# A change to a kernel

A Trainium2 kernel in raw Bass. Each change is traced through the code before it is run; then its result is given, and at the end why.

## The kernel

This version passes the check below. Parts that the changes do not touch are left out, as marked.

~~~python
from contextlib import ExitStack
import concourse.bass as bass
from concourse import mybir
F32 = mybir.dt.float32
I32 = mybir.dt.int32
ALU = mybir.AluOpType
ACT = mybir.ActivationFunctionType
AX_X = mybir.AxisListType.X
P = 128
G = 4
ROW = G * P
NEG_BIG = -2.0 ** 126
# ... lines 13 to 15 left out
def ds(start, size):
    return bass.ds(start, size)
def wait(eng, sem, value):
    if not (isinstance(value, int) and value <= 0):
        eng.wait_ge(sem, value)
class Chain:
    def __init__(self, eng, sem, per, first=0):
        self.eng, self.sem, self.per, self.first = eng, sem, per, first
        self.base, self.n = first, 0
    def body(self, number):
        self.base, self.n = self.first + number * self.per, 0
# ... lines 27 to 29 left out
    def wait(self, n=None):
        self.eng.wait_ge(self.sem, self.base + (self.n if n is None else n))
def gnn_program(nc, x, src, dst, edge_attr_2, edge_attr_32, node_vec1, node_vec1_n2,
                spline_w, root_w, att_w, bias, gine_eps, gine_w1, gine_b1, gine_w2, gine_b2, out):
    N, D = x.shape
    E = src.shape[0]
    K = 5
    LAST = gine_eps.shape[0] - 1
    assert P % D == 0 and spline_w.shape[0] == K * K
    B = P // D
    COLS = -(-N // P)
    NT = COLS * P
    LASTP = N - (P - 1) * COLS
    HEAD = 112
    STEP = 3 * B
    CH = 4 * STEP
    CHUNKS = COLS // CH
    TAIL = COLS - CHUNKS * CH
    assert CHUNKS % 2 == 0 and 0 < TAIL < CH
    HALF = CHUNKS // 2
    STEPS = [list(range(0, CH, STEP)), list(range(0, TAIL, STEP))]
    NSTEP = CHUNKS * len(STEPS[0]) + len(STEPS[1])
    SLOT_USES = (HALF + 1, HALF)
    MAIN = E // P
    REST = E - MAIN * P
    TILES = -(-(MAIN + 1) // (2 * G)) * 2 * G
# ... lines 56 to 60 left out
    AW = D + 1
# ... lines 62 to 66 left out
    with ExitStack() as ctx:
        def sb(name, shape, dt=F32):
            return ctx.enter_context(nc.sbuf_tensor(name, shape, dt))
        def sem(name):
            return ctx.enter_context(nc.semaphore(name))
        def pair(name):
            return [sem(name + "_0"), sem(name + "_1")]
        xs = sb("xs", [P, COLS, D])
# ... lines 75 to 82 left out
        hat = [sb("hat0", [P, TILES, K]), sb("hat1", [P, TILES, K])]
        ident = sb("ident", [P, P])
# ... lines 85 to 87 left out
        root = sb("root", [P, P + B])
# ... lines 89 to 93 left out
        w1 = sb("w1", [P, P])
        w2 = sb("w2", [P, P])
        b1 = sb("b1", [P, 1])
        b2 = sb("b2", [P, 1])
# ... lines 98 to 106 stand in the diff
        first_at = [sb(f"first_at{k}", [P, G], I32) for k in range(2)]
        key_at = [sb(f"key_at{k}", [P, G]) for k in range(2)]
        st = [sb(f"st{k}", [P, G, SW]) for k in range(2)]
        st_new = [sb(f"st_new{k}", [P, G, SW]) for k in range(2)]
        msg = [sb(f"msg{k}", [P, G, D]) for k in range(2)]
        val = [sb(f"val{k}", [P, G, AW]) for k in range(2)]
        tmax = [sb(f"tmax{k}", [P, 2, G]) for k in range(2)]
        expo = [sb(f"expo{k}", [P, 2, G]) for k in range(2)]
# ... lines 115 to 121 stand in the diff
            if start is not None:
                at[0] = start
            n = 1
            for s in shape:
                n *= s
            v = arena[:, at[0]:at[0] + n]
            at[0] += n
            assert at[0] <= ARENA
            if len(shape) == 2:
                v = v.rearrange("p (a b) -> p a b", a=shape[0])
            if len(shape) == 3:
                v = v.rearrange("p (a b c) -> p a b c", a=shape[0], b=shape[1])
            return v
# ... lines 135 to 137 left out
        z = cut([G, K, D])
        ty = cut([G, K, D])
        zt_a = cut([ROW])
        zt_b = cut([ROW])
        lw = cut([G, D])
        ZERO = 1048
# ... lines 144 to 158 stand in the diff
        zeroed = sem("zeroed")
        x_in = pair("x_in")
        turned, turned_sb, mixed, unmixed = sem("turned"), sem("turned_sb"), sem("mixed"), sem("unmixed")
        rooted = sem("rooted")
        init_stored = pair("init_stored")
        e0 = sem("e0_steps")
        rows_at, keys_at, dst_rows_at = sem("rows_at"), sem("keys_at"), sem("dst_rows_at")
        x_got, st_got = pair("x_got"), pair("st_got")
        z_ready, z_turned, z_turned_sb, y_ready = sem("z_ready"), sem("z_turned"), sem("z_turned_sb"), sem("y_ready")
        y_used, t_ready, t_row, max_ready = sem("y_used"), sem("t_ready"), sem("t_row"), sem("max_ready")
        key_row, apart_ready, same_ready = sem("key_row"), sem("apart_ready"), sem("same_ready")
        expo_in, expo_out, val_ready, sum_ready, st_ready = (sem("expo_in"), sem("expo_out"), sem("val_ready"),
                                                             sem("sum_ready"), sem("st_ready"))
        first_ready = sem("first_ready")
        st_sent = pair("st_sent")
        ge = [None] + [sem(f"e{l}_steps") for l in (1, 2, 3)]
        g_rows_at, g_keys_at, g_firsts_at = sem("g_rows_at"), sem("g_keys_at"), sem("g_firsts_at")
        g_got, attr_in = pair("g_got"), pair("attr_in")
        g_key_row, g_same, g_sent_in, g_relu, g_sum, g_sum_sb = (sem("g_key_row"), sem("g_same"), sem("g_sent_in"),
                                                                 sem("g_relu"), sem("g_sum"), sem("g_sum_sb"))
        agg_sent = pair("agg_sent")
        n_steps = [sem(f"n{l}_steps") for l in range(4)]
        n_in = pair("n_in")
        n_expo_in, n_expo_out, n_share, n_scaled = sem("n_expo_in"), sem("n_expo_out"), sem("n_share"), sem("n_scaled")
        n_y, n_centred, n_squared, n_rstd, n_done = (sem("n_y"), sem("n_centred"), sem("n_squared"), sem("n_rstd"),
                                                     sem("n_done"))
        n_var, n_std = sem("n_var"), sem("n_std")
        n_weighted = sem("n_weighted")
        m_h, m_turned, m_turned_sb, m_hid, m_hid_sb, m_out, m_out_sb, m_back, m_back_used = (
            sem("m_h"), sem("m_turned"), sem("m_turned_sb"), sem("m_hid"), sem("m_hid_sb"), sem("m_out"),
            sem("m_out_sb"), sem("m_back"), sem("m_back_used"))
# ... lines 190 to 201 left out
        def sizes(n, c):
            w = min(STEP, n - c) * D
            assert w % P == 0 or w < P
            return min(P, w), -(-w // P) * P
        def cols(i, s):
            return (2 * i + s) * CH
        def chunks(eng, body):
            body(0, 0, CH)
            body(0, 1, CH)
            with eng.Fori(1, HALF - 1) as i:
                body(i, 0, CH)
                body(i, 1, CH)
# ... lines 214 to 219 stand in the diff
            with eng.Fori(1, NG // 2 - 1) as i:
                body(i, 0)
                body(i, 1)
            body(NG // 2 - 1, 0)
            body(NG // 2 - 1, 1)
# ... lines 225 to 240 left out
        def loaded(l, i, s):
            if l == 0:
                return 32 * (i + 1)
            return 32 * SLOT_USES[s] + 16 * ((l - 1) * SLOT_USES[s] + i + 1)
# ... lines 245 to 251 left out
        def in_layer(l, i, s):
            return l * (CHUNKS + 1) + 2 * i + s
# ... lines 254 to 259 left out
        def _(sp):
# ... lines 261 to 277 left out
            for i in range(K):
                to = w_a[i * D:(i + 1) * D, :, :] if i < B else w_b[:, :, :]
# ... lines 280 to 284 left out
            def load_x(i, s, n):
# ... lines 286 to 289 left out
                to = y[s].rearrange("p c w -> p (c w)")
# ... lines 291 to 293 left out
                if have:
                    sp.dma_start(to[P - 1:P, 0:have * D], x_last[:, ds(c, have * D)]).then_inc(x_in[s], 16)
            def store_init(i, s, n):
                sp.wait_ge(rooted, 2 * i + s + 1)
                c = cols(i, s) * SW
                for t in range(2):
                    sp.dma_start(table(state[t], SW)[:, ds(c, n * SW)],
                                 node_in[s][0][:, 0:n, :].rearrange("p c w -> p (c w)")).then_inc(init_stored[s], 16)
                    if n == TAIL:
                        sp.dma_start(state[t][NT:RT, :].rearrange("(p c) w -> p (c w)", p=P),
                                     node_in[s][0][:, 0:G, :].rearrange("p c w -> p (c w)")).then_inc(init_stored[s], 16)
# ... lines 305 to 309 left out
            with sp.Fori(1, HALF - 1) as i:
                load_and_store(i, 0, CH)
                load_and_store(i, 1, CH)
            load_and_store(HALF - 1, 0, CH)
            load_and_store(HALF - 1, 1, CH)
# ... lines 315 to 323 stand in the diff
                piece = max(n for n in range(1, ZERO + 1) if per % n == 0)
                sp.dma_start(t.rearrange("(p c) w -> p (c w)", p=P).rearrange("p (a b) -> p a b", b=piece),
                             zeros[:, 0:piece].unsqueeze(1).to_broadcast([P, per // piece, piece])).then_inc(zeroed, 16)
            def load_attr(i, k):
                wait(sp, g_relu, 2 * i + k - 1)
                if isinstance(i, int) and (2 * i + k + 1) * G > MAIN:
                    left = MAIN - (2 * i + k) * G
                    sp.dma_start(attr[k][:, 0:left, :], edge_attr_32[0:MAIN * P, :].rearrange(
                        "(p t) w -> p t w", p=P)[:, MAIN - left:MAIN, :]).then_inc(attr_in[k], 16)
                    sp.dma_start(attr[k][0:REST, left, :], edge_attr_32[MAIN * P:E, :]).then_inc(attr_in[k], 16)
                    return
                sp.dma_start(attr[k][:, :, :].rearrange("p t w -> p (t w)"),
                             edge_attr_32[0:MAIN * P, :].rearrange("(p t) w -> p (t w)", p=P)[
# ... lines 337 to 343 stand in the diff
                            sp.dma_start(node_in[s][t][:, 0:n, :].rearrange("p c w -> p (c w)"),
                                         table(state[t], SW)[:, ds(c, n * SW)]).then_inc(n_in[s], 16)
                    else:
                        w = AW if l == 1 else D
                        sp.dma_start(node_in[s][0].rearrange("p c w -> p (c w)")[:, 0:n * w],
                                     table(agg[l], w)[:, ds(cols(i, s) * w, n * w)]).then_inc(n_in[s], 16)
                return body
            def store_nodes(l, i, s, n):
                c = cols(i, s) * D
                if l == 2:
                    sp.wait_ge(n_weighted, 2 * i + s + 1)
                    sp.dma_start(table(xt[3], D)[:, ds(c, n * D)],
                                 node_in[s][1].rearrange("p c w -> p (c w)")[:, 0:n * D]).then_inc(x_stored[s], 16)
                    return
                sp.wait_ge(n_done, in_layer(l, i, s) + 1)
                if l < 3:
                    sp.dma_start(table(xt[l + 1], D)[:, ds(c, n * D)], xs_flat[:, ds(c, n * D)]).then_inc(x_stored[s], 16)
                else:
                    sp.dma_start(out_head[:, ds(c, n * D)], xs_flat[0:HEAD, ds(c, n * D)]).then_inc(out_stored[s], 16)
                    sp.dma_start(out_mid[:, ds(c, n * D)], xs_flat[HEAD:P - 1, ds(c, n * D)]).then_inc(out_stored[s], 16)
            def nodes(l):
# ... lines 365 to 367 left out
                with sp.Fori(1, HALF) as i:
                    for s in range(2):
                        load(i, s, CH)
                        store_nodes(l, i - 1, s, CH)
                load(HALF, 0, TAIL)
                store_nodes(l, HALF - 1, 0, CH)
                store_nodes(l, HALF - 1, 1, CH)
# ... lines 375 to 380 stand in the diff
                nodes(l)
            sp.dma_start(out_last, xs_flat[P - 1:P, 0:LASTP * D]).then_inc(last_stored, 16)
            for s in range(2):
# ... lines 384 to 386 left out
        def _(pool):
# ... lines 388 to 422 left out
                pool.wait_ge(dst_rows_at, k + 1)
                gather_x(k)
            after_initial(pool)
# ... lines 426 to 457 stand in the diff
                    pool.wait_ge(g_rows_at, (l - 1) * NG + 2 * i + k + 1)
                    gather(xg[k], xt[l], src_at[k], g_got[k])
                def body(i, k):
                    g = (l - 1) * NG + 2 * i + k
                    pool.wait_ge(g_sum_sb, g + 1)
                    pool.wait_ge(g_firsts_at, g + 1)
                    wait(pool, agg_sent[1 - k], 16 * G * ((l - 1) * (NG // 2) + i + k))
                    scatter(agg[l], first_at[k], sums[k][:, :, 0:AW if l == 1 else D], agg_sent[k], compute_op=ALU.add)
                    if not is_last(i, k, 2):
                        get(i + 1, k)
# ... lines 468 to 471 left out
                get(0, 1)
                groups(pool, body)
            for l in (1, 2, 3):
# ... lines 475 to 492 stand in the diff
            def stage_keys(i, k, key, done):
                copy(key_at[k][:, :], key[:, ds((2 * i + k) * G, G)]).then_inc(done, 1)
            def stage_src(i, k, done):
                copy(src_at[k][:, :], src_row[:, ds((2 * i + k) * G, G)]).then_inc(done, 1)
# ... lines 497 to 501 left out
            def ahead0(i, k):
# ... lines 503 to 506 left out
                copy(zt_b[0:D, :], psum[0:D, 3, :]).then_inc(z_turned_sb, 1)
            def same0(i, k):
# ... lines 509 to 511 left out
                for a in range(G):
                    last = nc.scalar.activation(same[k][:, a, 0:(a + 1) * P], apart[:, a, 0:(a + 1) * P],
                                                ACT.Identity, bias=one[:, 0:1], scale=-1.0 / NEG_BIG)
                last.then_inc(same_ready, 1)
# ... lines 516 to 530 left out
                    same0(i + k, 1 - k)
            after_initial(act)
            ahead0(0, 0)
# ... lines 534 to 569 stand in the diff
                def prepare(i, k):
                    stage_src(i, k, g_rows_at)
                    stage_keys(i, k, dst_key, g_keys_at)
                def body(i, k):
                    g = (l - 1) * NG + 2 * i + k
                    act.wait_ge(g_got[k], 16 * G * ((l - 1) * (NG // 2) + i + 1))
                    if not is_last(i, k, 2):
                        act.wait_ge(g_key_row, g + 1)
                        act.wait_ge(g_same, g + 1)
                        prepare(i + 1, k)
                    if l == 1:
                        act.wait_ge(g_sent_in, g + 1)
                        wait(act, g_sum, g - 1)
                        nc.scalar.activation(val[k][:, :, 0:D], xg[k][:, :, :], ACT.Relu).then_inc(g_relu, 1)
                    wait(act, agg_sent[k], 16 * G * ((l - 1) * (NG // 2) + i))
                    if l > 1:
                        copy(first_at[k][:, :], dst_first[:, ds((2 * i + k) * G, G)]).then_inc(g_firsts_at, 1)
                    act.wait_ge(g_sum, g + 1)
                    w = AW if l == 1 else D
                    copy(sums[k][:, :, 0:w], bank(6 + k, G * w).rearrange("p (t w) -> p t w", w=w)).then_inc(g_sum_sb, 1)
# ... lines 590 to 595 left out
                after_edges(act, l)
                nodes(l)
        @block.tensor
# ... lines 599 to 622 stand in the diff
                                               ident[:, :])
                return last
            def turn0(i, k):
# ... lines 626 to 631 left out
                for t in range(G):
                    nc.tensor.transpose(psum[:, 2, t * P:(t + 1) * P],
                                        z[:, t, 0:B, :].rearrange("p k d -> p (k d)"), ident[:, :])
                    last = nc.tensor.transpose(psum[0:D, 3, t * P:(t + 1) * P], z[:, t, B, :], ident[:, :])
                last.then_inc(z_turned, 1)
            def spline0(i, k):
# ... lines 638 to 640 left out
                for t in range(G):
# ... lines 642 to 644 left out
                    last = nc.tensor.matmul(o, zt_b[0:D, t * P:(t + 1) * P],
# ... lines 646 to 652 left out
            def sum_shared(k, v, w, done):
                for a in range(G):
                    for b in range(a, G):
                        last = nc.tensor.matmul(psum[:, 6 + k, a * w:(a + 1) * w], same[k][:, b, a * P:(a + 1) * P],
# ... lines 657 to 675 left out
            def edges(l):
# ... lines 677 to 681 left out
                def body(i, k):
                    g = (l - 1) * NG + 2 * i + k
                    if not is_last(i, k, 1):
                        prepare(i + k, 1 - k)
                    pe.wait_ge(g_same, g + 1)
                    if l == 1:
                        pe.wait_ge(g_relu, g + 1)
                    else:
                        pe.wait_ge(g_got[k], 16 * G * ((l - 1) * (NG // 2) + i + 1))
                    wait(pe, g_sum_sb, g - 1)
                    sum_shared(k, val[k] if l == 1 else xg[k], AW if l == 1 else D, g_sum)
# ... lines 693 to 729 stand in the diff
            begin = Chain(dve, setup_steps, 0)
            def link(ins):
                begin.step(ins)
                begin.wait()
            v.memset(src_row[:, MAIN:TILES], -1)
# ... lines 735 to 742 stand in the diff
            for row, key in ((src_row, src_key), (dst_row, dst_key)):
                v.tensor_copy(key[:, :], row[:, :])
# ... lines 745 to 757 left out
            dve.wait_ge(consts_in, 16 * (5 * B + K + 4))
# ... lines 759 to 761 left out
            link(v.tensor_tensor(root[:, 0:P], root[:, 0:P], ident[:, :], ALU.add))
            link(v.tensor_scalar(eps1[:, :], eps1[:, :], 1.0, None, ALU.add))
            for s in range(2):
                link(v.memset(node_in[s][0], 0.0))
                link(v.memset(node_in[s][0][:, :, 1], NEG_BIG))
# ... lines 767 to 778 stand in the diff
                        bias_b[:, :].unsqueeze(1).unsqueeze(1).to_broadcast([P, nb, per, D]), ALU.add)
                    v.tensor_copy(node_in[s][0][:, c:c + w, 0].rearrange("p (b a) -> p b a", b=nb),
                                  o[:, :, P:P + per]).then_inc(unmixed, 1)
                dve.wait_ge(unmixed, step + 1)
# ... lines 783 to 802 left out
            def count_earlier(k):
                for a in range(G):
                    w = (a + 1) * P
                    at = a * (a + 1) // 2 * P
                    last = v.tensor_tensor_reduce(out=junk[:, at:at + w], in0=same[k][:, a, 0:w],
# ... lines 808 to 817 left out
            def apart0(i, k):
# ... lines 819 to 821 left out
                for a in range(G):
                    last = v.tensor_scalar(apart[:, a, :], bank(0), key_at[k][:, a:a + 1], NEG_BIG,
# ... lines 824 to 828 left out
            def message0(i, k):
# ... lines 830 to 832 left out
                for b in range(2):
                    last = v.tensor_tensor(
# ... lines 835 to 848 left out
            def max0(i, k):
                for a in range(G):
                    last = v.tensor_tensor_reduce(out=apart[:, a, :], in0=apart[:, a, :], in1=bank(1), scale=1.0,
# ... lines 852 to 854 left out
            def body0(i, k):
# ... lines 856 to 888 left out
                v.tensor_tensor(st_new[k][:, :, 2:SW], st_new[k][:, :, 2:SW],
                                bank(6 + k, G * AW).rearrange("p (t w) -> p t w", w=AW), ALU.add).then_inc(st_ready, 1)
# ... lines 891 to 902 left out
            max0(0, 0)
            c.first, c.per = c.n, E0_STEPS
# ... lines 905 to 922 stand in the diff
                        v.tensor_tensor(sm(0), a[:, :, 1], sm(2), ALU.subtract)
                        v.tensor_tensor(sm(1), b[:, :, 1], sm(2), ALU.subtract).then_inc(n_expo_in, 1)
                        dve.wait_ge(n_expo_out, 2 * i + s + 1)
                        v.tensor_tensor(sm(5), a[:, :, 2 + D], sm(0), ALU.mult)
                        c.step(v.tensor_tensor(sm(6), b[:, :, 2 + D], sm(1), ALU.mult))
# ... lines 928 to 932 left out
                        c.step(v.reciprocal(sm(2), sm(2)))
                        c.wait()
                        v.tensor_tensor(sm(3), sm(1), sm(2), ALU.mult).then_inc(n_share, 1)
                        c.step(v.tensor_tensor(sm(4), sm(0), sm(2), ALU.mult))
# ... lines 937 to 982 stand in the diff
                nonlocal c
                c = Chain(dve, ge[l], 2)
                def body(i, k):
                    c.body(2 * i + k)
                    g = (l - 1) * NG + 2 * i + k
                    dve.wait_ge(g_key_row, g + 1)
                    wait(dve, g_sum, g - 1)
                    for a in range(G):
                        w = (a + 1) * P
                        last = v.tensor_scalar(same[k][:, a, 0:w], bank(k)[:, 0:w], key_at[k][:, a:a + 1], None,
                                               ALU.is_equal)
                    last.then_inc(g_same, 1)
                    if l == 1:
                        dve.wait_ge(attr_in[k], attr_loaded(i, k))
                        dve.wait_ge(g_got[k], 16 * G * (i + 1))
                        v.tensor_tensor(xg[k][:, :, :], xg[k][:, :, :], attr[k][:, :, :], ALU.add).then_inc(g_sent_in, 1)
                        dve.wait_ge(g_same, g + 1)
                        count_earlier(k)
                        c.wait()
                        wait(dve, agg_sent[k], 16 * G * i)
                        cs = ds((2 * i + k) * G, G)
                        first_edges(k, dst_rel[:, cs], [first_at[k][:, :], dst_first[:, cs]], g_firsts_at)
# ... lines 1005 to 1036 left out
~~~

## The check

Each version is built for the chip and then run in the instruction-level simulator with its race detector on. The run must end, and the outputs must be finite and agree with the reference within bounds. A version can fail by a data race, a semaphore race, a deadlock, NaN or inf, wrong values, a read of memory that it has not written, or a refusal by the build. The simulator fills memory that was never written with NaN and refuses most reads of bytes that still belong to an earlier tile.

## Change 1, to the kernel above

~~~diff
--- before.py
+++ after.py
@@ -98,9 +98,9 @@
         eps1 = sb("eps1", [P, 1])
         one = sb("one", [P, 1])
         ln_eps = sb("ln_eps", [P, 1])
-        cj = sb("cj", [P, COLS])
-        ci = sb("ci", [P, COLS])
-        deg = hat[0][:, :, :].rearrange("p t k -> p (t k)")[:, 0:COLS]
+        cj = hat[0][:, :, :].rearrange("p t k -> p (t k)")[:, 0:COLS]
+        deg = hat[0][:, :, :].rearrange("p t k -> p (t k)")[:, COLS:2 * COLS]
+        ci = hat[1][:, :, :].rearrange("p t k -> p (t k)")[:, 0:COLS]
         xg = [sb(f"xg{k}", [P, G, D]) for k in range(2)]
         src_at = [sb(f"src_at{k}", [P, G], I32) for k in range(2)]
         dst_at = [sb(f"dst_at{k}", [P, G], I32) for k in range(2)]
@@ -115,7 +115,7 @@
         count = [sb(f"count{k}", [P, G]) for k in range(2)]
         attr = [sb(f"attr{k}", [P, G, D]) for k in range(2)]
         sums = [sb(f"sums{k}", [P, G, AW]) for k in range(2)]
-        ARENA = 13952
+        ARENA = 15168
         arena = sb("arena", [P, ARENA])
         at = [0]
         def cut(shape, start=None):
@@ -144,15 +144,14 @@
         zeros = cut([ZERO], ARENA - ZERO)
         node_in = [[cut([CH, SW], 0), cut([CH, SW])], [cut([CH, SW]), cut([CH, SW])]]
         y = [cut([CH, D]), cut([CH, D])]
-        sq = cut([CH, D])
-        xT = [cut([STEP * D]) for _ in range(2)]
-        hT = cut([STEP * D])
-        oT = cut([STEP * D])
+        sq = [cut([CH, D]), cut([CH, D])]
+        xT, hT, oT = ([cut([STEP * D]) for _ in range(2)] for _ in range(3))
         scratch = sb("scratch", [P, B, D])
         small = sb("small", [P, 2, 8, CH])
         psum = ctx.enter_context(nc.psum_tensor("psum", [P, 8, 512], F32))
         pool_consts = sem("pool_consts")
         cleared = sem("cleared")
+        factors_cleared = sem("factors_cleared")
         pool_turns, sp_turns = sem("pool_turns"), sem("sp_turns")
         edges_in, consts_in, nodes_in, last_stored = sem("edges_in"), sem("consts_in"), sem("nodes_in"), sem("last_stored")
         setup, setup_steps = sem("setup"), sem("setup_steps")
@@ -214,6 +213,30 @@
             body(HALF - 1, 0, CH)
             body(HALF - 1, 1, CH)
             body(HALF, 0, TAIL)
+        def before(i, s):
+            if isinstance(i, int) and 2 * i + s == 0:
+                return None
+            return (i, 0, CH) if s else (i - 1, 1, CH)
+        def behind(i, s):
+            if isinstance(i, int) and i == HALF:
+                return None
+            if not s:
+                return (i, 1, CH)
+            return (i + 1, 0, TAIL if isinstance(i, int) and i == HALF - 1 else CH)
+        def steps_at(i, s, n, lag):
+            per = len(STEPS[0])
+            for m in range(len(STEPS[n == TAIL])):
+                number = (2 * i + s) * per + m - lag
+                if isinstance(number, int) and number < 0:
+                    yield None
+                elif m >= lag:
+                    yield number, (m - lag) % 2, STEPS[0][m - lag], n
+                else:
+                    yield number, (m - lag) % 2, STEPS[0][m - lag], CH
+        def steps_left(lag):
+            for m in range(len(STEPS[1]) - lag, len(STEPS[1])):
+                number = CHUNKS * len(STEPS[0]) + m
+                yield (number, m % 2, STEPS[1][m], TAIL) if m >= 0 else (number, m % 2, STEPS[0][m], CH)
         def groups(eng, body):
             body(0, 0)
             body(0, 1)
@@ -315,9 +338,6 @@
             load_and_store(HALF, 0, TAIL)
             store_init(HALF - 1, 1, CH)
             store_init(HALF, 0, TAIL)
-            for v, to in ((node_vec1, cj), (node_vec1_n2, ci)):
-                sp.dma_start(to[0:P - 1, :], v[0:(P - 1) * COLS, :].rearrange("(p c) a -> p (c a)", p=P - 1)).then_inc(nodes_in, 16)
-                sp.dma_start(to[P - 1:P, 0:LASTP], v[(P - 1) * COLS:N, :].rearrange("(p c) a -> p (c a)", p=1)).then_inc(nodes_in, 16)
             sp.wait_ge(setup, 1)
             for t in agg[1:]:
                 per = RT // P * t.shape[1]
@@ -337,7 +357,7 @@
                                  :, ds((2 * i + k) * (G * D), G * D)]).then_inc(attr_in[k], 16)
             def load_nodes(l):
                 def body(i, s, n):
-                    wait(sp, n_done, in_layer(l, i, s) - 1)
+                    wait(sp, n_centred, in_layer(l, i, s) - 1)
                     if l == 0:
                         c = cols(i, s) * SW
                         for t in range(2):
@@ -375,6 +395,11 @@
                 store_nodes(l, HALF, 0, TAIL)
             after_states(sp)
             nodes(0)
+            sp.wait_ge(factors_cleared, 1)
+            for v, to in ((node_vec1, cj), (node_vec1_n2, ci)):
+                for a, b in ((0, HEAD), (HEAD, P - 1)):
+                    sp.dma_start(to[a:b, :], v[a * COLS:b * COLS, :].rearrange("(p c) a -> p (c a)", p=b - a)).then_inc(nodes_in, 16)
+                sp.dma_start(to[P - 1:P, 0:LASTP], v[(P - 1) * COLS:N, :].rearrange("(p c) a -> p (c a)", p=1)).then_inc(nodes_in, 16)
             groups(sp, load_attr)
             for l in (1, 2, 3):
                 after_edges(sp, l)
@@ -426,32 +451,42 @@
             groups(pool, body0)
             send_states(NG // 2 - 1, 1)
             def nodes(l):
-                def body(i, s, n):
-                    rst = small[:, s, 7, 0:n].unsqueeze(2).to_broadcast([P, n, D])
-                    xc = xs[:, ds(cols(i, s), n), :]
+                def flat(t, n):
+                    return t.rearrange("p c w -> p (c w)")[:, 0:n * D].rearrange("p (c w) -> p c w", w=D)
+                def factor(f, n):
+                    return f.unsqueeze(2).to_broadcast([P, n, D])
+                def scale(i, s, n):
                     if l == 0:
                         pool.wait_ge(n_share, 2 * i + s + 1)
-                        share = small[:, s, 3, 0:n].unsqueeze(2).to_broadcast([P, n, D])
-                        v = node_in[s][1][:, 0:n, 2:2 + D]
-                        nc.gpsimd.tensor_tensor(v, v, share, ALU.mult).then_inc(n_scaled, 1)
-                    if l >= 2:
+                        v, f = node_in[s][1][:, 0:n, 2:2 + D], small[:, s, 3, 0:n]
+                    else:
                         pool.wait_ge(n_in[s], loaded(l, i, s))
-                        if l == 2:
-                            pool.wait_ge(n_share, CHUNKS + 2)
-                        by = deg if l == 2 else ci
-                        v = node_in[s][0].rearrange("p c w -> p (c w)")[:, 0:n * D].rearrange("p (c w) -> p c w", w=D)
-                        nc.gpsimd.tensor_tensor(v, v, by[:, ds(cols(i, s), n)].unsqueeze(2).to_broadcast([P, n, D]),
-                                                ALU.mult).then_inc(n_scaled, 1)
+                        v, f = flat(node_in[s][0], n), (deg if l == 2 else ci)[:, ds(cols(i, s), n)]
+                    nc.gpsimd.tensor_tensor(v, v, factor(f, n), ALU.mult).then_inc(n_scaled, 1)
+                def finish(i, s, n):
+                    x_now = xs[:, ds(cols(i, s), n), :]
                     if l != 2:
                         pool.wait_ge(n_rstd, in_layer(l, i, s) + 1)
-                        nc.gpsimd.tensor_tensor(xc, y[s][:, 0:n, :], rst, ALU.mult).then_inc(n_done, 1)
+                        nc.gpsimd.tensor_tensor(x_now, y[s][:, 0:n, :], factor(small[:, s, 7, 0:n], n),
+                                                ALU.mult).then_inc(n_done, 1)
                     else:
                         pool.wait_ge(n_done, in_layer(l, i, s) + 1)
                         wait(pool, x_stored[s], 16 * (2 * SLOT_USES[s] + i))
-                        v = node_in[s][1].rearrange("p c w -> p (c w)")[:, 0:n * D].rearrange("p (c w) -> p c w", w=D)
-                        nc.gpsimd.tensor_tensor(v, xc, cj[:, ds(cols(i, s), n)].unsqueeze(2).to_broadcast([P, n, D]),
+                        nc.gpsimd.tensor_tensor(flat(node_in[s][1], n), x_now, factor(cj[:, ds(cols(i, s), n)], n),
                                                 ALU.mult).then_inc(n_weighted, 1)
+                def body(i, s, n):
+                    if l == 0:
+                        scale(i, s, n)
+                    if l >= 2 and behind(i, s):
+                        scale(*behind(i, s))
+                    if before(i, s):
+                        finish(*before(i, s))
+                if l == 2:
+                    pool.wait_ge(n_share, CHUNKS + 2)
+                if l >= 2:
+                    scale(0, 0, CH)
                 chunks(pool, body)
+                finish(HALF, 0, TAIL)
             nodes(0)
             def edges(l):
                 def get(i, k):
@@ -475,18 +510,17 @@
                 edges(l)
                 after_edges(pool, l)
                 if l == 2:
-                    pool.wait_ge(nodes_in, 16 * 4)
+                    pool.wait_ge(nodes_in, 16 * 6)
                 nodes(l)
         @block.scalar
         def _(act):
             copy = nc.scalar.copy
             def turned_x(i, s, n):
-                for m, c in enumerate(STEPS[n == TAIL]):
-                    step = (2 * i + s) * len(STEPS[0]) + m
+                for step, k, c, n in steps_at(i, s, n, 0):
                     rows, wide = sizes(n, c)
                     act.wait_ge(turned, step + 1)
                     wait(act, mixed, step - 1)
-                    copy(xT[m % 2][0:rows, 0:wide], psum[0:rows, m % 2, 0:wide]).then_inc(turned_sb, 1)
+                    copy(xT[k][0:rows, 0:wide], psum[0:rows, k, 0:wide]).then_inc(turned_sb, 1)
             act.wait_ge(setup, 1)
             def stage_dst(i, k):
                 copy(dst_at[k][:, :], dst_row[:, ds((2 * i + k) * G, G)]).then_inc(dst_rows_at, 1)
@@ -534,36 +568,64 @@
             same0(0, 0)
             groups(act, body0)
             def nodes(l):
+                def square(i, s, n):
+                    q = in_layer(l, i, s)
+                    act.wait_ge(n_centred, q + 1)
+                    wait(act, n_var, q - 1)
+                    nc.scalar.activation(sq[s][:, 0:n, :], y[s][:, 0:n, :], ACT.Square, scale=D ** -0.5).then_inc(n_squared, 1)
+                def deviation(i, s, n):
+                    act.wait_ge(n_var, in_layer(l, i, s) + 1)
+                    nc.scalar.activation(small[:, s, 7, 0:n], small[:, s, 6, 0:n], ACT.Sqrt,
+                                         bias=ln_eps[:, 0:1]).then_inc(n_std, 1)
+                def turn(step, k, c, n):
+                    rows, wide = sizes(n, c)
+                    act.wait_ge(m_turned, step + 1)
+                    wait(act, m_hid, step - 1)
+                    copy(xT[k][0:rows, 0:wide], psum[0:rows, k, 0:wide]).then_inc(m_turned_sb, 1)
+                def hidden(step, k, c, n):
+                    rows, wide = sizes(n, c)
+                    act.wait_ge(m_hid, step + 1)
+                    wait(act, m_out, step - 1)
+                    nc.scalar.activation(hT[k][0:rows, 0:wide], psum[0:rows, 2 + k, 0:wide], ACT.Relu,
+                                         bias=b1[0:rows, 0:1]).then_inc(m_hid_sb, 1)
+                def result(step, k, c, n):
+                    rows, wide = sizes(n, c)
+                    act.wait_ge(m_out, step + 1)
+                    wait(act, m_back, step - 1)
+                    nc.scalar.activation(oT[k][0:rows, 0:wide], psum[0:rows, 4 + k, 0:wide], ACT.Relu,
+                                         bias=b2[0:rows, 0:1]).then_inc(m_out_sb, 1)
                 def body(i, s, n):
-                    q = in_layer(l, i, s)
                     if l == 0:
                         act.wait_ge(n_expo_in, 2 * i + s + 1)
                         v = small[:, s, 0:2, 0:n]
                         nc.scalar.activation(v, v, ACT.Exp).then_inc(n_expo_out, 1)
-                    if l == 1:
-                        act_mlp(i, s, n)
-                    act.wait_ge(n_centred, q + 1)
-                    wait(act, n_rstd, q)
-                    nc.scalar.activation(sq[:, 0:n, :], y[s][:, 0:n, :], ACT.Square, scale=D ** -0.5).then_inc(n_squared, 1)
-                    act.wait_ge(n_var, q + 1)
-                    nc.scalar.activation(small[:, s, 7, 0:n], small[:, s, 6, 0:n], ACT.Sqrt,
-                                         bias=ln_eps[:, 0:1]).then_inc(n_std, 1)
-                def act_mlp(i, s, n):
-                    for m, c in enumerate(STEPS[n == TAIL]):
-                        step = (2 * i + s) * len(STEPS[0]) + m
-                        rows, wide = sizes(n, c)
-                        act.wait_ge(m_turned, step + 1)
-                        wait(act, m_hid, step - 1)
-                        copy(xT[m % 2][0:rows, 0:wide], psum[0:rows, m % 2, 0:wide]).then_inc(m_turned_sb, 1)
-                        act.wait_ge(m_hid, step + 1)
-                        wait(act, m_out, step)
-                        nc.scalar.activation(hT[0:rows, 0:wide], psum[0:rows, 2, 0:wide], ACT.Relu,
-                                             bias=b1[0:rows, 0:1]).then_inc(m_hid_sb, 1)
-                        act.wait_ge(m_out, step + 1)
-                        wait(act, m_back, step)
-                        nc.scalar.activation(oT[0:rows, 0:wide], psum[0:rows, 3, 0:wide], ACT.Relu,
-                                             bias=b2[0:rows, 0:1]).then_inc(m_out_sb, 1)
-                chunks(act, body)
+                    square(i, s, n)
+                    if before(i, s):
+                        deviation(*before(i, s))
+                def body_mlp(i, s, n):
+                    two = before(i, s) and before(*before(i, s)[:2])
+                    for m, (a, b, c) in enumerate(zip(*(steps_at(i, s, n, lag) for lag in range(3)))):
+                        turn(*a)
+                        if b:
+                            hidden(*b)
+                        if c:
+                            result(*c)
+                        if m == 0 and two:
+                            square(*two)
+                    if two:
+                        deviation(*two)
+                if l == 1:
+                    chunks(act, body_mlp)
+                    for st_ in steps_left(1):
+                        hidden(*st_)
+                    for st_ in steps_left(2):
+                        result(*st_)
+                    for q in ((HALF - 1, 1, CH), (HALF, 0, TAIL)):
+                        square(*q)
+                        deviation(*q)
+                else:
+                    chunks(act, body)
+                    deviation(HALF, 0, TAIL)
             after_states(act)
             nodes(0)
             def edges(l):
@@ -599,24 +661,31 @@
         def _(pe):
             pe.wait_ge(pool_consts, 2)
             pe.wait_ge(setup, 2)
+            def turn_x(step, k, c, n, s):
+                rows, wide = sizes(n, c)
+                wait(pe, turned_sb, step - 1)
+                for b in range(0, wide, P):
+                    last = nc.tensor.transpose(psum[0:rows, k, b:b + P],
+                                               y[s].rearrange("p c w -> p (c w)")[:, c * D + b:c * D + b + rows],
+                                               ident[:, :])
+                last.then_inc(turned, 1)
+            def mix_x(step, k, c, n):
+                rows, wide = sizes(n, c)
+                pe.wait_ge(turned_sb, step + 1)
+                wait(pe, unmixed, step - 1)
+                for b in range(0, wide, P):
+                    o = psum[:, 2 + k, b // P * (P + B):(b // P + 1) * (P + B)]
+                    last = nc.tensor.matmul(o, xT[k][0:rows, b:b + P], root[0:rows, :], start=True, stop=True)
+                last.then_inc(mixed, 1)
             def body_x(i, s, n):
                 pe.wait_ge(x_in[s], x_loaded(i, s))
-                for m, c in enumerate(STEPS[n == TAIL]):
-                    step = (2 * i + s) * len(STEPS[0]) + m
-                    rows, wide = sizes(n, c)
-                    wait(pe, turned_sb, step - 1)
-                    for b in range(0, wide, P):
-                        last = nc.tensor.transpose(psum[0:rows, m % 2, b:b + P],
-                                                   y[s].rearrange("p c w -> p (c w)")[:, c * D + b:c * D + b + rows],
-                                                   ident[:, :])
-                    last.then_inc(turned, 1)
-                    pe.wait_ge(turned_sb, step + 1)
-                    wait(pe, unmixed, step - 1)
-                    for b in range(0, wide, P):
-                        o = psum[:, 2 + m % 2, b // P * (P + B):(b // P + 1) * (P + B)]
-                        last = nc.tensor.matmul(o, xT[m % 2][0:rows, b:b + P], root[0:rows, :], start=True, stop=True)
-                    last.then_inc(mixed, 1)
+                for a, b in zip(steps_at(i, s, n, 0), steps_at(i, s, n, 1)):
+                    turn_x(*a, s)
+                    if b:
+                        mix_x(*b)
             chunks(pe, body_x)
+            for st_ in steps_left(1):
+                mix_x(*st_)
             def rows_of(to, column):
                 for t in range(G):
                     last = nc.tensor.transpose(to[:, t * P:(t + 1) * P], column[:, t:t + 1].to_broadcast([P, P]),
@@ -693,37 +762,51 @@
                 after_nodes(pe, l - 1)
                 prepare(0, 0)
                 groups(pe, body)
+            def turn(step, k, c, n, s):
+                rows, wide = sizes(n, c)
+                wait(pe, m_turned_sb, step - 1)
+                for b in range(0, wide, P):
+                    last = nc.tensor.transpose(
+                        psum[0:rows, k, b:b + P],
+                        node_in[s][1].rearrange("p c w -> p (c w)")[:, c * D + b:c * D + b + rows], ident[:, :])
+                last.then_inc(m_turned, 1)
+            def hidden(step, k, c, n):
+                rows, wide = sizes(n, c)
+                pe.wait_ge(m_turned_sb, step + 1)
+                wait(pe, m_hid_sb, step - 1)
+                nc.tensor.matmul(psum[0:rows, 2 + k, 0:wide], w1[0:rows, 0:rows], xT[k][0:rows, 0:wide],
+                                 start=True, stop=True).then_inc(m_hid, 1)
+            def result(step, k, c, n):
+                rows, wide = sizes(n, c)
+                pe.wait_ge(m_hid_sb, step + 1)
+                wait(pe, m_out_sb, step - 1)
+                nc.tensor.matmul(psum[0:rows, 4 + k, 0:wide], w2[0:rows, 0:rows], hT[k][0:rows, 0:wide],
+                                 start=True, stop=True).then_inc(m_out, 1)
+            def turn_back(step, k, c, n):
+                rows, wide = sizes(n, c)
+                pe.wait_ge(m_out_sb, step + 1)
+                wait(pe, m_back_used, step - 1)
+                for b in range(0, wide, P):
+                    last = nc.tensor.transpose(psum[:, 6 + k, b:b + rows], oT[k][0:rows, b:b + P],
+                                               ident[0:rows, 0:rows])
+                last.then_inc(m_back, 1)
             def mlp(i, s, n):
-                for m, c in enumerate(STEPS[n == TAIL]):
-                    step = (2 * i + s) * len(STEPS[0]) + m
-                    rows, wide = sizes(n, c)
-                    if m == 0:
-                        pe.wait_ge(m_h, 2 * i + s + 1)
-                    wait(pe, m_turned_sb, step - 1)
-                    for b in range(0, wide, P):
-                        last = nc.tensor.transpose(psum[0:rows, m % 2, b:b + P],
-                                                   y[s].rearrange("p c w -> p (c w)")[:, c * D + b:c * D + b + rows],
-                                                   ident[:, :])
-                    last.then_inc(m_turned, 1)
-                    pe.wait_ge(m_turned_sb, step + 1)
-                    wait(pe, m_hid_sb, step)
-                    nc.tensor.matmul(psum[0:rows, 2, 0:wide], w1[0:rows, 0:rows], xT[m % 2][0:rows, 0:wide],
-                                     start=True, stop=True).then_inc(m_hid, 1)
-                    pe.wait_ge(m_hid_sb, step + 1)
-                    wait(pe, m_out_sb, step)
-                    nc.tensor.matmul(psum[0:rows, 3, 0:wide], w2[0:rows, 0:rows], hT[0:rows, 0:wide],
-                                     start=True, stop=True).then_inc(m_out, 1)
-                    pe.wait_ge(m_out_sb, step + 1)
-                    wait(pe, m_back_used, step - 1)
-                    for b in range(0, wide, P):
-                        last = nc.tensor.transpose(psum[:, 4 + m % 2, b:b + rows], oT[0:rows, b:b + P],
-                                                   ident[0:rows, 0:rows])
-                    last.then_inc(m_back, 1)
+                pe.wait_ge(m_h, 2 * i + s + 1)
+                for a, *rest in zip(*(steps_at(i, s, n, lag) for lag in range(4))):
+                    turn(*a, s)
+                    for stage, b in zip((hidden, result, turn_back), rest):
+                        if b:
+                            stage(*b)
             for l in (1, 2, 3):
                 edges(l)
                 if l == 1:
                     after_edges(pe, 1)
                     chunks(pe, mlp)
+                    left = [list(steps_left(lag)) for lag in (1, 2, 3)]
+                    while any(left):
+                        for stage, steps in zip((hidden, result, turn_back), left):
+                            if steps:
+                                stage(*steps.pop(0))
         @block.vector
         def _(dve):
             v = nc.vector
@@ -735,8 +818,6 @@
             v.memset(dst_row[:, MAIN:TILES], -1)
             for t in (root, w1, w2):
                 v.memset(t[:, :], 0.0)
-            v.memset(cj[P - 32:P, LASTP:COLS], 0.0)
-            v.memset(ci[P - 32:P, LASTP:COLS], 0.0)
             v.memset(attr2[:, MAIN:TILES, :], 0.0).then_inc(cleared, 1)
             dve.wait_ge(edges_in, 16 * 6)
             dve.wait_ge(pool_consts, 2)
@@ -767,12 +848,11 @@
             dve.sem_inc(setup, 1)
             def root_body(i, s, n):
                 wait(dve, init_stored[s], 32 * i)
-                for m, c in enumerate(STEPS[n == TAIL]):
-                    step = (2 * i + s) * len(STEPS[0]) + m
+                for step, k, c, n in steps_at(i, s, n, 0):
                     w = min(STEP, n - c)
                     nb, per = -(-w // B), min(B, w)
                     dve.wait_ge(mixed, step + 1)
-                    o = psum[:, 2 + m % 2, 0:nb * (P + B)].rearrange("p (b f) -> p b f", f=P + B)
+                    o = psum[:, 2 + k, 0:nb * (P + B)].rearrange("p (b f) -> p b f", f=P + B)
                     v.tensor_tensor(
                         xs[:, ds(cols(i, s) + c, w), :].rearrange("p (b a) d -> p b a d", b=nb),
                         o[:, :, 0:per * D].rearrange("p b (a d) -> p b a d", d=D),
@@ -905,18 +985,14 @@
             groups(dve, body0)
             def nodes(l):
                 c = Chain(dve, n_steps[l], N_STEPS[l])
-                def body(i, s, n):
-                    c.body(2 * i + s)
+                def front(i, s, n):
                     q = in_layer(l, i, s)
                     sm = lambda j: small[:, s, j, 0:n]
                     wide = lambda a: a.unsqueeze(2).to_broadcast([P, n, D])
                     x_now = xs[:, ds(cols(i, s), n), :]
                     yy = y[s][:, 0:n, :]
-                    if l != 2:
-                        wait(dve, n_done, q - 1)
-                    if l < 2:
+                    if l == 0:
                         dve.wait_ge(n_in[s], loaded(l, i, s))
-                    if l == 0:
                         a, b = (t[:, 0:n, :] for t in node_in[s])
                         c.step(v.tensor_tensor(sm(2), a[:, :, 1], b[:, :, 1], ALU.max))
                         c.wait()
@@ -937,46 +1013,69 @@
                         c.wait()
                         c.step(v.tensor_tensor(a[:, :, 2:2 + D], a[:, :, 2:2 + D], wide(sm(4)), ALU.mult))
                         c.wait()
+                        wait(dve, n_done, q - 1)
                         c.step(v.tensor_tensor(yy, a[:, :, 2:2 + D], x_now, ALU.add))
                         c.wait()
                         dve.wait_ge(n_scaled, 2 * i + s + 1)
                         c.step(v.tensor_tensor(yy, yy, b[:, :, 2:2 + D], ALU.add))
+                        c.wait()
                     elif l == 1:
-                        a = node_in[s][0].rearrange("p c w -> p (c w)")[:, 0:n * AW].rearrange("p (c w) -> p c w", w=AW)
-                        v.tensor_copy(deg[:, ds(cols(i, s), n)], a[:, :, D])
-                        v.scalar_tensor_tensor(out=yy, in0=x_now, scalar=eps1[:, 0:1], in1=a[:, :, 0:D],
-                                               op0=ALU.mult, op1=ALU.add).then_inc(m_h, 1)
-                        for m, c0 in enumerate(STEPS[n == TAIL]):
-                            step = (2 * i + s) * len(STEPS[0]) + m
-                            w = min(STEP, n - c0)
+                        wait(dve, n_done, q - 1)
+                        for step, k, c0, n_ in steps_at(i, s, n, 0):
+                            w = min(STEP, n_ - c0)
                             dve.wait_ge(m_back, step + 1)
-                            ins = v.tensor_tensor(
-                                y[s][:, c0:c0 + w, :], psum[:, 4 + m % 2, 0:w * D].rearrange("p (c d) -> p c d", d=D),
-                                xs[:, ds(cols(i, s) + c0, w), :], ALU.add)
-                            ins.then_inc(m_back_used, 1)
+                            v.tensor_tensor(y[s][:, c0:c0 + w, :],
+                                            psum[:, 6 + k, 0:w * D].rearrange("p (c d) -> p c d", d=D),
+                                            xs[:, ds(cols(i, s) + c0, w), :], ALU.add).then_inc(m_back_used, 1)
                         dve.wait_ge(m_back_used, step + 1)
                     else:
                         a = node_in[s][0].rearrange("p c w -> p (c w)")[:, 0:n * D].rearrange("p (c w) -> p c w", w=D)
                         dve.wait_ge(n_scaled, (l - 1) * (CHUNKS + 1) + 2 * i + s + 1)
+                        wait(dve, n_done, q - 1)
                         c.step(v.tensor_tensor(yy, a, x_now, ALU.add))
-                    if l != 1:
                         c.wait()
                     c.step(v.tensor_reduce(sm(5), yy, AX_X, ALU.add))
                     c.wait()
                     c.step(v.tensor_scalar(sm(5), sm(5), 1.0 / D, None, ALU.mult))
                     c.wait()
                     v.tensor_tensor(yy, yy, wide(sm(5)), ALU.subtract).then_inc(n_centred, 1)
+                def back(i, s, n):
+                    q = in_layer(l, i, s)
                     dve.wait_ge(n_squared, q + 1)
-                    v.tensor_reduce(sm(6), sq[:, 0:n, :], AX_X, ALU.add).then_inc(n_var, 1)
+                    v.tensor_reduce(small[:, s, 6, 0:n], sq[s][:, 0:n, :], AX_X, ALU.add).then_inc(n_var, 1)
                     dve.wait_ge(n_std, q + 1)
-                    v.reciprocal(sm(7), sm(7)).then_inc(n_rstd, 1)
+                    v.reciprocal(small[:, s, 7, 0:n], small[:, s, 7, 0:n]).then_inc(n_rstd, 1)
                     if l == 2:
                         dve.wait_ge(n_rstd, q + 1)
-                        v.tensor_tensor(x_now, yy, wide(sm(7)), ALU.mult).then_inc(n_done, 1)
+                        v.tensor_tensor(xs[:, ds(cols(i, s), n), :], y[s][:, 0:n, :],
+                                        small[:, s, 7, 0:n].unsqueeze(2).to_broadcast([P, n, D]),
+                                        ALU.mult).then_inc(n_done, 1)
+                def mlp_input(i, s, n):
+                    dve.wait_ge(n_in[s], loaded(l, i, s))
+                    wait(dve, m_turned, (2 * i + s - 1) * len(STEPS[0]))
+                    a = node_in[s][0].rearrange("p c w -> p (c w)")[:, 0:n * AW].rearrange("p (c w) -> p c w", w=AW)
+                    v.tensor_copy(deg[:, ds(cols(i, s), n)], a[:, :, D])
+                    v.scalar_tensor_tensor(
+                        out=node_in[s][1].rearrange("p c w -> p (c w)")[:, 0:n * D].rearrange("p (c w) -> p c w", w=D),
+                        in0=xs[:, ds(cols(i, s), n), :], scalar=eps1[:, 0:1], in1=a[:, :, 0:D],
+                        op0=ALU.mult, op1=ALU.add).then_inc(m_h, 1)
+                def body(i, s, n):
+                    c.body(2 * i + s)
+                    if l == 1 and behind(i, s):
+                        mlp_input(*behind(i, s))
+                    front(i, s, n)
+                    if before(i, s):
+                        back(*before(i, s))
                     assert c.n == N_STEPS[l]
+                if l == 1:
+                    mlp_input(0, 0, CH)
                 chunks(dve, body)
+                back(HALF, 0, TAIL)
             after_states(dve)
             nodes(0)
+            for f in (cj, ci):
+                last = v.memset(f[P - 32:P, LASTP:COLS], 0.0)
+            last.then_inc(factors_cleared, 1)
             for k in range(2):
                 v.memset(val[k][:, :, D], 1.0)
             def edges(l):
~~~

### Trace

1. Hunks in order.
 - cj, ci and deg become views of hat[0] and hat[1].
 - ARENA goes from 13952 to 15168. sq is doubled, and xT, hT, oT are two each. One semaphore, `factors_cleared`, is added.
 - New helpers: `before`, `behind`, `steps_at`, `steps_left`.
 - The node_vec loads move behind nodes(0), six DMAs.
 - load_nodes waits on n_centred instead of n_done.
 - Pool nodes is split into scale and finish; nodes_in goes to 16*6.
 - ACT turned_x takes its steps from `steps_at`, and ACT nodes is pipelined. PE body_x and the MLP are pipelined over banks 0 to 7.
 - The cj/ci memsets move. DVE nodes is split into front, back and mlp_input, and the MLP input moves from y[s] to node_in[s][1].

2. Arena size. `assert P % D == 0` with z of K blocks, B of them in one transpose and one left over, gives B=4, D=32, STEP=12, CH=48. SW is 2+D+1=35.
 - node_in 4*1680=6720; y to 9792; sq to 12864; six step buffers of 384 to 15168. This equals ARENA exactly, so `assert at[0] <= ARENA` holds.
 - zeros now starts at 14120 and overlaps part of hT and all of oT. Both are first written in the layer 1 MLP, after layer 1's scatters into agg, which need the zeroed table. xT (12864 to 13632), used in the root phase, stays clear of zeros.

3. Tail length. N is not printed. ZERO=1048=8*131 fits `per` for the tables of width D when COLS+4 is a multiple of 131. COLS=782 (786=6*131) also meets the assertions: CHUNKS=16, TAIL=14, tail steps [0, 12], widths 384 and 64. That matches N=100000, LASTP=686. Other lengths are possible; this one is taken for the traces.
 - Space: two tensors of 782 floats go (6256 B) and the arena adds 4864 B, so the total shrinks. The views need 1564 of TILES*5 floats, fine for E above about 40000.

4. steps_at and steps_left. Chunk 0, lag 1, m=0 gives number -1, so None. A middle chunk q, lag 3, m=0 gives 4q-3, k=(-3)%2=1, STEPS[0][-3]=12. Step 4q-3 has m=1 of the previous chunk: column 12, odd. These agree.
 - Tail q=16: lag 2 yields 62, 63 and steps_left(2) yields 64, 65. Lag 3 yields 61, 62, then 63, 64, 65. Lag 1 yields 63, 64, then 65. Every step appears once with the right n. Rebinding n in the caller does not touch the generator's n.

5. Root phase. turn_x(t) waits `turned_sb` t-1, so bank t%2 has been copied out. mix_x(t) waits `unmixed` t-1 for bank 2+k, and ACT waits `mixed` t-1 for xT[k]. Turn 1 needs nothing from mix 0, and mix 0 needs only copy 0. The y reload wait is left out, but either turned or mixed of q-2 is reached once chunk q-1 is loaded.

6. MLP banks and buffers. At iteration t PE runs turn(t), hidden(t-1), result(t-2), turn_back(t-3), in banks k, 2+k, 4+k, 6+k. Each stage waits for the evacuation of two steps earlier: `wait(pe, m_hid_sb, step - 1)` and its siblings. ACT guards xT by m_hid, hT by m_out and oT by m_back, each at step-1. No bank is written while it is read.

7. Can PE and ACT block each other? PE result(t-2) needs ACT hidden(t-2), from ACT iteration t-1. turn_back(t-3) needs result(t-3), also from t-1. ACT hidden(t-1) needs PE hidden(t-1), issued before anything in PE iteration t that waits on ACT iteration t. No cycle.

8. DVE in layer 1. Body q does mlp_input(q+1), front(q), back(q-1). front(q) needs turn_back(4q+3) from PE iteration 4q+6, in chunk q+1; its m_h was raised first in this body. mlp_input(q+1) waits m_turned 4q, so node_in[s][1] of chunk q-1 is consumed. For (0,0) the value is -4 and the helper skips it.
 - back(q-2), in body q-1, needs deviation(q-2) from the end of ACT chunk q. ACT gets there because `m_back` 4q needs only m_back_used 4q-2, given by front(q-1).

9. Tail, the tightest point. ACT runs only m=0 and m=1, then deviation(14), which waits n_var from back(14) in DVE body 15, behind front(15). That needs m_back 64, so ACT result(63). Lag 2 at m=1 is exactly 63, so it precedes the deviation. A tail of one step would have hung; two do not.
 - PE then drains hidden(65), result(64), turn_back(63). They need ACT turn(65), hidden(64) and result(63), all issued. DVE front(15) proceeds. After that ACT does hidden 65, results 64 and 65, then the squares and deviations of 15 and 16. Square 16 waits n_var 16 counted within the layer less one, which body 16 gives before its n_std wait.

10. Is n_centred too early for load_nodes? The load of q overwrites the slot of q-2. In layer 0, front(q-2) read both halves, including Pool's product through n_scaled, before centring. In layer 1 only node_in[s][0] is loaded, read by mlp_input(q-2). In layers 2 and 3 the add precedes centring. finish uses y and small or, for l=2, node_in[s][1], which no load touches then.

11. y, sq and small. front(q) writes y[s] after n_done q-1, so finish(q-2) or, in layer 2, back(q-2), and hence its square, is over. sq[s] is guarded by `wait(act, n_var, q - 1)`. small[s,7] is rewritten by deviation(q), which follows n_var(q), which follows front(q) and so finish(q-2) or, in layer 2, back(q-2). At layer starts slot 0 follows the tail of slot 0; the edge phase lies between, and its fences are partly left out, unchanged.

12. Pool order. Layer 0: scale(q), then finish(q-1). DVE front(q) wants finish(q-2), from body q-1. ACT runs square(q) before deviation(q-1), and DVE centres q before back(q-1). Layers 2 and 3: scale(q+1) wants load(q+1), behind SP's store(q-2), which wants finish(q-2), done in Pool body q-1, and n_centred of q-1, whose n_scaled is already given. No cycle. finish passes its own i, so `x_stored` 16*(2*SLOT_USES+i) stays right.

13. Chain counts. front keeps every c.step, back and mlp_input add none, and `assert c.n == N_STEPS[l]` still matches. Layer 0's final c.wait is inlined.

14. cj and ci. Layer 0 has finished with hat when DVE leaves nodes(0). The memset covers partitions 96 to 127, columns 686 to 781; SP waits factors_cleared, then loads rows 0-111, 112-126 and 127. Six DMAs give 96, which Pool awaits before layer 2. deg sits at COLS:2*COLS of hat[0], apart from cj. DVE's nodes(0) needs nothing that SP issues after its wait.

15. Weighing. No fault follows from the printed lines. The riskiest new access is DVE's mlp_input into node_in[s][1] while PE transposes; `wait(dve, m_turned, (2 * i + s - 1) * len(STEPS[0]))` closes it. The remaining doubt is the unprinted fences and the inferred tail length. The forecast is a pass.

Verdict before the run: it passes the check (chance of passing: 85 in 100).

### Result

The version passed the check.

## Why change 1 passed

A near version failed with a data race:

~~~text
RaceCondition: Single-core race (core 0)
WRITE(arena) without proper synchronization with prior op READ(arena) which is PE instruction #7, but this WRITE is only synchronized with PE instructions through #6.
Prior Instruction I-2935 :  PE Matmult wait:S[turned_sb]>=1 out=[dt.float32@psum_set+1536:[[4096, 128], [1, 132]]] in=[dt.float32@root_set:[[132, 128], [1, 132]], dt.float32@arena_set+13248:[[15168, 128], [1, 128]]] start_tensor_calc=True stop_tensor_calc=True tile_size=(128, 128) tile_position=(0, 0) 
[cut]
~~~

From that version to this one:

~~~diff
--- before.py
+++ after.py
@@ -231,5 +231,5 @@
                     yield None
                 elif m >= lag:
-                    yield number, m % 2, STEPS[0][m], n
+                    yield number, (m - lag) % 2, STEPS[0][m - lag], n
                 else:
                     yield number, (m - lag) % 2, STEPS[0][m - lag], CH
@@ -803,7 +803,9 @@
                     after_edges(pe, 1)
                     chunks(pe, mlp)
-                    for lag, stage in ((1, hidden), (2, result), (3, turn_back)):
-                        for st_ in steps_left(lag):
-                            stage(*st_)
+                    left = [list(steps_left(lag)) for lag in (1, 2, 3)]
+                    while any(left):
+                        for stage, steps in zip((hidden, result, turn_back), left):
+                            if steps:
+                                stage(*steps.pop(0))
         @block.vector
         def _(dve):
~~~

The fragile place is `steps_at`. A lagged stage must use its own step's buffer and column, not the current iteration's. `yield number, (m - lag) % 2, STEPS[0][m - lag], n` does this: at chunk 0, m=1, lag 1 it yields step 0, k=0, column 0.

The near version yielded `m % 2` and `STEPS[0][m]`. Step 0 then got k=1, so `mix_x` read xT[1] (arena 12864+384=13248) and wrote bank 3 (3*512=1536). These are the two offsets in the message, with `wait:S[turned_sb]>=1`. The conflicting write is likely ACT's copy of step 1 into xT[1]. It waits `turned` 2, reached by three transposes per step, #1 to #6, and skips `mixed`, so matmul #7 is unordered. In the passing version step 0 reads xT[0], and the next writer of that buffer, step 2, waits `mixed` 1. The rule that the WRITE must be synchronized with the prior READ comes from the message.

The drain hunk guards a second place, not run. With a two-step tail, stage-by-stage draining puts result(65) before turn_back(63). result(65) needs ACT hidden(65), behind deviation(14), behind DVE front(15), which needs turn_back(63): a deadlock. `while any(left):` interleaves them.

On a chip. No chip run of this version is shown, and a pass in the simulator leaves that open.

The trace in hindsight. The forecast was right. Step 4 bears on it: it checked the numbers of lagged steps, but k and column only of one with m < lag, not in the branch `elif m >= lag`; steps 6 and 9 closed the buffers and the drain. One sentence of step 9 is false, without harm to the forecast: square 16 waits for `n_var` 15 within the layer, which back(14) in body 15 gives; it is deviation 15 that waits for 16, which body 16 gives before its `n_std` wait. The message confirms step 2's ARENA of 15168 and xT placement, and root's 132 columns confirm B=4. Step 3's COLS=782 and the two-step tail are inferred, and steps 4, 9 and 14 use them. Step 5's claim about the y reload rested on a left-out wait; step 11 left part of the fences between layers open. The pass settles these for the simulator only.

To carry over. When a loop is software-pipelined, check that every lagged stage takes buffer parity and column from its own step number. Then drain by hand, checking that no stage's last step is queued before an earlier one that its own wait needs through another engine.
